# Rework of the feed-forward tail: in-place output rows, a deeper statistics pipeline, one store semaphore, and earlier second-norm work in the last attention group

A Trainium2 kernel in raw Bass, reviewed for correctness before it was run.

## The reference

~~~python
import numpy as np
import jax
import jax.numpy as jnp
def _softmax(x, axis=-1):
    return jax.nn.softmax(x, axis=axis)
def _gelu(x):
    return jax.nn.gelu(x, approximate=True)
def _silu(x):
    return jax.nn.silu(x)
def _sigmoid(x):
    return jax.nn.sigmoid(x)
def _layernorm(x, axis=-1, eps=1e-05):
    m = jnp.mean(x, axis=axis, keepdims=True)
    v = jnp.var(x, axis=axis, keepdims=True)
    return (x - m) / jnp.sqrt(v + eps)
def _scatter_add(tgt, idx, src, axis=0):
    return tgt.at[idx].add(src)
def _segment_sum(src, seg, n):
    return jax.ops.segment_sum(src, seg, n)
kernel_name = 'mk_sandwich_d1_jaxref_r8_5503b9'
def setup_inputs(seed: int=0):
    np.random.seed(seed)
    _w = jnp.asarray
    def _L0_attn_setup():
        import jax, jax.numpy as jnp
        import numpy as np
        from jax import lax
        BLOCK_LEN = 128
        NEG_INF = -1000000000.0
        key = jax.random.key(seed)
        ks = jax.random.split(key, 8)
        N, L, Dm = (2, 1024, 512)
        W, H, dh = (128, 16, 64)
        s = lambda fan: 1.0 / np.sqrt(fan)
        return {'inputs': jax.random.normal(ks[0], (N, L, Dm), jnp.float32), 'conv_w': jax.random.normal(ks[1], (3, Dm, 3 * W), jnp.float32) * s(3 * Dm), 'conv_b': jnp.zeros((3 * W,), jnp.float32), 'wq': jax.random.normal(ks[2], (W, H, dh), jnp.float32) * s(W), 'bq': jnp.zeros((H, dh), jnp.float32), 'wk': jax.random.normal(ks[3], (W, H, dh), jnp.float32) * s(W), 'bk': jnp.zeros((H, dh), jnp.float32), 'wv': jax.random.normal(ks[4], (W, H, dh), jnp.float32) * s(W), 'bv': jnp.zeros((H, dh), jnp.float32), 'wo': jax.random.normal(ks[5], (H, dh, W), jnp.float32) * s(H * dh), 'bo': jnp.zeros((W,), jnp.float32), 'proj_w': jax.random.normal(ks[6], (W, Dm), jnp.float32) * s(W), 'proj_b': jnp.zeros((Dm,), jnp.float32)}
    _L0_attn_in = _L0_attn_setup()
    def _L0_ffn_setup():
        import jax, jax.numpy as jnp
        import numpy as np
        IMAGE_START_POS = 34
        Q_START = IMAGE_START_POS + 72 + 1
        Q_END = -1
        LORA_ALPHA = 32
        LORA_RANK = 16
        SCALING = LORA_ALPHA / LORA_RANK
        key = jax.random.key(seed)
        ks = jax.random.split(key, 7)
        B_, S, D, O, E, R = (4, 256, 512, 512, 8, LORA_RANK)
        s = 0.02
        return {'x': jax.random.normal(ks[0], (B_, S, D), jnp.float32), 'W': jax.random.normal(ks[1], (O, D), jnp.float32) * s, 'b': jax.random.normal(ks[2], (O,), jnp.float32) * s, 'A': jax.random.normal(ks[3], (E, R, D), jnp.float32) * s, 'B': jax.random.normal(ks[4], (E, O, R), jnp.float32) * s, 'router_W': jax.random.normal(ks[5], (E, D), jnp.float32) * s, 'router_b': jax.random.normal(ks[6], (E,), jnp.float32) * s}
    _L0_ffn_in = _L0_ffn_setup()
    _d = {'L0_attn_inputs': _L0_attn_in['inputs'], 'L0_attn_conv_w': _L0_attn_in['conv_w'], 'L0_attn_conv_b': _L0_attn_in['conv_b'], 'L0_attn_wq': _L0_attn_in['wq'], 'L0_attn_bq': _L0_attn_in['bq'], 'L0_attn_wk': _L0_attn_in['wk'], 'L0_attn_bk': _L0_attn_in['bk'], 'L0_attn_wv': _L0_attn_in['wv'], 'L0_attn_bv': _L0_attn_in['bv'], 'L0_attn_wo': _L0_attn_in['wo'], 'L0_attn_bo': _L0_attn_in['bo'], 'L0_attn_proj_w': _L0_attn_in['proj_w'], 'L0_attn_proj_b': _L0_attn_in['proj_b'], 'L0_ffn_W': _L0_ffn_in['W'], 'L0_ffn_b': _L0_ffn_in['b'], 'L0_ffn_A': _L0_ffn_in['A'], 'L0_ffn_B': _L0_ffn_in['B'], 'L0_ffn_router_W': _L0_ffn_in['router_W'], 'L0_ffn_router_b': _L0_ffn_in['router_b']}
    _x0 = _d['L0_attn_inputs']
    _d['L0_attn_inputs'] = jax.random.normal(jax.random.fold_in(jax.random.key(seed), 1), (1, 2048, 512), dtype=_x0.dtype)
    del _x0
    return _d
def reference(L0_attn_inputs, L0_attn_conv_w, L0_attn_conv_b, L0_attn_wq, L0_attn_bq, L0_attn_wk, L0_attn_bk, L0_attn_wv, L0_attn_bv, L0_attn_wo, L0_attn_bo, L0_attn_proj_w, L0_attn_proj_b, L0_ffn_W, L0_ffn_b, L0_ffn_A, L0_ffn_B, L0_ffn_router_W, L0_ffn_router_b):
    def _L0_attn_ref(inputs, conv_w, conv_b, wq, bq, wk, bk, wv, bv, wo, bo, proj_w, proj_b):
        import jax, jax.numpy as jnp
        import numpy as np
        from jax import lax
        BLOCK_LEN = 128
        NEG_INF = -1000000000.0
        N, L, Dm = inputs.shape
        x = lax.conv_general_dilated(inputs, conv_w, window_strides=(1,), padding='SAME', dimension_numbers=('NWC', 'WIO', 'NWC')) + conv_b
        q, k, v = jnp.split(x, 3, axis=-1)
        W_ = q.shape[-1]
        nb = L // BLOCK_LEN
        q = q.reshape(N * nb, BLOCK_LEN, W_)
        k = k.reshape(N * nb, BLOCK_LEN, W_)
        v = v.reshape(N * nb, BLOCK_LEN, W_)
        dh = wq.shape[-1]
        qh = jnp.einsum('btd,dhe->bthe', q, wq) + bq
        kh = jnp.einsum('btd,dhe->bthe', k, wk) + bk
        vh = jnp.einsum('btd,dhe->bthe', v, wv) + bv
        scale = 1.0 / jnp.sqrt(jnp.asarray(dh, qh.dtype))
        scores = jnp.einsum('bqhe,bkhe->bhqk', qh * scale, kh)
        causal = jnp.tril(jnp.ones((BLOCK_LEN, BLOCK_LEN), bool))
        scores = jnp.where(causal, scores, NEG_INF)
        p = jax.nn.softmax(scores, axis=-1)
        o = jnp.einsum('bhqk,bkhe->bqhe', p, vh)
        o = jnp.einsum('bqhe,hed->bqd', o, wo) + bo
        o = o.reshape(N, L, W_)
        return o @ proj_w + proj_b
    def _L0_ffn_ref(x, W, b, A, B, router_W, router_b):
        import jax, jax.numpy as jnp
        import numpy as np
        IMAGE_START_POS = 34
        Q_START = IMAGE_START_POS + 72 + 1
        Q_END = -1
        LORA_ALPHA = 32
        LORA_RANK = 16
        SCALING = LORA_ALPHA / LORA_RANK
        x_q = x[:, Q_START:Q_END, :]
        q = x_q.mean(axis=1)
        logits = q @ router_W.T + router_b
        routing = jax.nn.softmax(logits, axis=-1)
        base = x @ W.T + b
        t = jnp.einsum('bsd,erd->bser', x, A)
        lora = jnp.einsum('bser,eor,be->bso', t, B, routing) * SCALING
        return base + lora
    x = L0_attn_inputs
    x = x + _layernorm(_L0_attn_ref(_layernorm(x, axis=-1), L0_attn_conv_w, L0_attn_conv_b, L0_attn_wq, L0_attn_bq, L0_attn_wk, L0_attn_bk, L0_attn_wv, L0_attn_bv, L0_attn_wo, L0_attn_bo, L0_attn_proj_w, L0_attn_proj_b), axis=-1)
    x = x + _layernorm(_L0_ffn_ref(_layernorm(x, axis=-1), L0_ffn_W, L0_ffn_b, L0_ffn_A, L0_ffn_B, L0_ffn_router_W, L0_ffn_router_b), axis=-1)
    return x
_drawn_inputs = setup_inputs
def setup_inputs(seed=0):
    import zlib
    import numpy as np
    out = dict(_drawn_inputs(seed))
    spreads = {'L0_attn_conv_b': (0.0, 0.1),
     'L0_attn_bq': (0.0, 0.1),
     'L0_attn_bk': (0.0, 2.0),
     'L0_attn_bv': (0.0, 0.1),
     'L0_attn_bo': (0.0, 0.1),
     'L0_attn_proj_b': (0.0, 0.1)}
    factors = {'L0_ffn_router_W': 8.0, 'L0_ffn_router_b': 64.0}
    for name, (base, spread) in spreads.items():
        noise = np.random.default_rng([zlib.crc32(name.encode()), seed]).standard_normal(out[name].shape)
        drawn = base * np.exp(spread * noise) if base else spread * noise
        out[name] = jnp.asarray(drawn.astype(out[name].dtype))
    for name, factor in factors.items():
        out[name] = (out[name] * factor).astype(out[name].dtype)
    return out
~~~

## The kernel before

This version passed the check below.

Parts that the change does not touch are left out, as marked.

~~~python
from contextlib import ExitStack
import concourse.bass as bass
from concourse import mybir
F32 = mybir.dt.float32
F32R = mybir.dt.float32r
BF16 = mybir.dt.bfloat16
ALU = mybir.AluOpType
ACT = mybir.ActivationFunctionType
AX_X = mybir.AxisListType.X
P = 128
EPS = 1e-5
MASKED = -1e9
LORA_SCALING = 2.0
Q_START, Q_END = 107, -1
def attention_ffn_sandwich(
    nc: bass.Bass, x: bass.AP, conv_w: bass.AP, conv_b: bass.AP,
    wq: bass.AP, bq: bass.AP, wk: bass.AP, bk: bass.AP, wv: bass.AP, bv: bass.AP,
    wo: bass.AP, bo: bass.AP, proj_w: bass.AP, proj_b: bass.AP,
    ffn_w: bass.AP, ffn_b: bass.AP, lora_a: bass.AP, lora_b: bass.AP,
    router_w: bass.AP, router_b: bass.AP, out: bass.AP,
):
    _, L, D = x.shape
    C, H, E = wq.shape
    TAPS = conv_w.shape[0]
    NE, R = lora_a.shape[:2]
    KT = D // P
    NBLK = L // P
    GB = 4
    GT = GB * P
    NG = NBLK // GB
    NP = H // 2
    NK = TAPS * KT
    NH = NK // 2
    SCALE = float(E) ** -0.5
# ... lines 35 to 39 left out
    with ExitStack() as ctx:
        def sb(name, shape, dt=F32, scope=ctx):
            return scope.enter_context(nc.sbuf_tensor(name, shape, dt))
        def bank(name):
            return ctx.enter_context(nc.psum_tensor(name, [P, 512], F32))
        def sem(name):
            return ctx.enter_context(nc.semaphore(name))
# ... lines 47 to 89 left out
        NB = 3 * NP + 3 + 1
# ... lines 91 to 112 left out
        S_BANK = [bank("scores0"), bank("scores1")]
        Q_BANK, K_BANK = bank("proj_q"), bank("proj_k")
        T_BANK = [bank("trans0"), bank("trans1")]
        V_BANK = bank("context")
        O_BANK = bank("attn_out")
        CONV_BANK = [Q_BANK, K_BANK, V_BANK]
        VH_BANK = [T_BANK[0], T_BANK[1], V_BANK]
        PJ_BANK = S_BANK
        x_first, x_rest, edge_in, small_in = sem("x_first"), sem("x_rest"), sem("edge_in"), sem("small_in")
        w_in = [sem(f"w_in{i}") for i in range(4)]
        ffn_in = sem("ffn_in")
        out_done = [sem(f"out_done{i}") for i in range(GB)]
        pool_const, dve_const, bias_done = sem("pool_const"), sem("dve_const"), sem("bias_done")
        bias_full = sem("bias_full")
        w_hi_done, w_split = sem("w_hi_done"), sem("w_split")
        edge_zero, edge_step, edge_n, edge_full = sem("edge_zero"), sem("edge_step"), sem("edge_n"), sem("edge_full")
        edge_hi_done, edge_split = sem("edge_hi_done"), sem("edge_split")
        edge_var, edge_rstd = sem("edge_var"), sem("edge_rstd")
        ln1_raw, ln1_stats, ln1_var, ln1_rstd = sem("ln1_raw"), sem("ln1_stats"), sem("ln1_var"), sem("ln1_rstd")
        xn_ready, xt_full, xt_hi_done, xt_split = sem("xn_ready"), sem("xt_full"), sem("xt_hi_done"), sem("xt_split")
        halo_done, conv_full, qkv_hi_done, qkv_split = sem("halo_done"), sem("conv_full"), sem("qkv_hi_done"), sem("qkv_split")
# ... lines 134 to 148 left out
        avg_step = sem("avg_step")
        sum_full, mean_ready, logit_full, route_step, lexp_ready = sem("sum_full"), sem("mean_ready"), sem("logit_full"), sem("route_step"), sem("lexp_ready")
        bs_ready, bs_hi_done, bs_split = sem("bs_ready"), sem("bs_hi_done"), sem("bs_split")
        x2_ready, x2_full, x2_hi_done, x2_split = sem("x2_ready"), sem("x2_full"), sem("x2_hi_done"), sem("x2_split")
        base_full, tt_full, tt_hi_done = sem("base_full"), sem("tt_full"), sem("tt_hi_done")
        base_free = sem("base_free")
        tt_split = sem("tt_split")
        y_scaled = sem("y_scaled")
        y_full, y_ready, y_raw, y_stats, y_var, y_rstd = sem("y_full"), sem("y_ready"), sem("y_raw"), sem("y_stats"), sem("y_var"), sem("y_rstd")
        yn_ready, res_ready = sem("yn_ready"), sem("res_ready")
        x2T_hi = xt_hi[:, :, 0:GT].rearrange("p k (s t) -> p s k t", s=2)
        x2T_lo = xt_lo[:, :, 0:GT].rearrange("p k (s t) -> p s k t", s=2)
        x2n = xn
        base = work
        tT_hi = wqk[:, 0:2, :].rearrange("p a n -> p (a n)")
        tT_lo = wqk[:, 2:4, :].rearrange("p a n -> p (a n)")
        aT_hi = ctx_hi[:, 0, :].rearrange("p (k c) -> p k c", k=KT)
        aT_lo = ctx_lo[:, 0, :].rearrange("p (k c) -> p k c", k=KT)
        bS_hi, bS_lo = ctx_hi[:, 1, :], ctx_lo[:, 1, :]
        colmean = pT[:, 0:KT, :]
        X2_BANK, BASE_BANK, TT_BANK, Y_BANK = T_BANK, [Q_BANK, K_BANK], V_BANK, S_BANK
        NJ = NBLK // 2
        FREE = NJ // 2
        FINISH = [(0, 0, 0, 2), (1, 1, 1, 1), (1, 1, 1, 2), (1, 1, 1, 2)]
        NY = GB
        def finish(j, place):
            done = sum(sum(f) for f in FINISH[:j - FREE]) + sum(FINISH[j - FREE][:place])
            return range(done, done + FINISH[j - FREE][place])
        def flat(t):
            return t[:, :, :].rearrange("p a n -> p (a n)")
        splits = [(flat(cw_hi)[:, i * 768:(i + 1) * 768], flat(cw_lo)[:, i * 768:(i + 1) * 768], 768, 1.0)
                  for i in range(NH)]
        splits += [(wq_hi[:, :], wq_lo[:, :], H * E, SCALE), (wk_hi[:, :], wk_lo[:, :], H * E, 1.0),
                   (wv_hi[:, :], wv_lo[:, :], H * E, 1.0), (flat(wo_hi), flat(wo_lo), NP * C, 1.0),
                   (pj_hi[:, :], pj_lo[:, :], D, 1.0)]
# ... lines 184 to 187 left out
        NW = len(splits)
        def landing(i):
            return vh[:, i % 4, 0:splits[i][2]]
        CH = [2, 0, 1]
        X_SLOTS = [3, 4, 5, 6]
        QK_AFTER = [1, 5]
        N_SMALL = 6
        N_FFN = KT + 5
        block = ctx.enter_context(nc.Block())
        @block.sync
        def _(sp):
            for b in range(GB):
                sp.dma_start(x1[:, b, :], xd[0, :, b, :]).then_inc(x_first, 16)
            sp.wait_ge(edge_zero, 1)
            for g in range(NG):
                if g > 0:
                    sp.dma_start(edge[2 * g:2 * g + 1, :], xrow[g * GT - 1:g * GT, :]).then_inc(edge_in, 16)
                if g < NG - 1:
                    sp.dma_start(edge[2 * g + 1:2 * g + 2, :], xrow[(g + 1) * GT:(g + 1) * GT + 1, :]).then_inc(edge_in, 16)
            for i in range(NW):
                if i >= 4:
                    sp.wait_ge(w_split, i - 3)
                src, kind = sources[i]
                dst = landing(i)
                if kind:
                    dst = dst.rearrange("p (t n) -> p t n", n=src.shape[2])
                sp.dma_start(dst, src).then_inc(w_in[i % 4], 16)
            for g in range(1, NG):
                sp.dma_start(x1[:, g * GB:(g + 1) * GB, :], xd[g]).then_inc(x_rest, 16)
            sp.wait_ge(conv_full, 3 * NG)
            sp.dma_start(w_raw[:, :, :], ffn_w.rearrange("(t p) d -> p t d", p=P)).then_inc(ffn_in, 16)
            for t in range(KT):
                sp.dma_start(b_raw[:, t, :, :], lora_b[:, t * P:(t + 1) * P, :].rearrange("e p r -> p e r")).then_inc(ffn_in, 16)
            sp.dma_start(a_raw[:, :], lora_a.rearrange("e r d -> (e r) d")).then_inc(ffn_in, 16)
            sp.dma_start(r_raw[:, :], router_w).then_inc(ffn_in, 16)
            sp.dma_start(r_bias[:, :], router_b.rearrange("(a e) -> a e", a=1).broadcast_to([P, NE])).then_inc(ffn_in, 16)
            sp.dma_start(y_bias[:, :], ffn_b.rearrange("(a e) -> a e", a=1).broadcast_to([P, D])).then_inc(ffn_in, 16)
            with sp.Fori(0, NBLK // NY) as i:
                for s in range(NY):
                    sp.wait_ge(res_ready, NY * i + (s + 1))
                    sp.dma_start(outd[bass.ds(NY * i + s, 1)].rearrange("n p d -> p (n d)"), rows[:, s, :]).then_inc(out_done[s], 16)
            for s in range(NY):
                sp.wait_ge(out_done[s], 16 * (NBLK // NY))
        def rsqrt_chain(pool, n, stats_sem, var_sem, done_sem, count, mv, ve, rs, half):
            pool.wait_ge(stats_sem, count)
            nc.gpsimd.tensor_tensor(ve, mv, eps_sb[0:ve.shape[0], 0:n], ALU.add).then_inc(var_sem, 1)
            pool.wait_ge(var_sem, count)
            nc.gpsimd.tensor_tensor(rs, ve, half, ALU.pow).then_inc(done_sem, 1)
        @block.gpsimd
        def _(pool):
            nc.gpsimd.memset(edge[:, :], 0.0).then_inc(edge_zero, 1)
            nc.gpsimd.memset(ident[:, :], 0.0).then_inc(pool_const, 1)
            nc.gpsimd.memset(neg_half[:, :], -0.5).then_inc(pool_const, 1)
            nc.gpsimd.memset(eps_sb[:, :], EPS).then_inc(pool_const, 1)
            pool.wait_ge(pool_const, 3)
            nc.gpsimd.affine_select(out=ident[:, :], in_=ident[:, :], compare_op=ALU.not_equal, fill=1.0,
                                    base=0, pattern=[[-1, P]], channel_multiplier=1).then_inc(pool_const, 1)
            rsqrt_chain(pool, GB, ln1_stats, ln1_var, ln1_rstd, 1, mv_1[:, :, 1], ve_1[:, :], rs_1[:, :], neg_half[:, :])
            rsqrt_chain(pool, 1, edge_n, edge_var, edge_rstd, 1, edge_mv[:, 1:2], edge_bn[:, 0:1], edge_bn[:, 1:2],
                        neg_half[0:2 * NG, 0:1])
            pool.wait_ge(pool_const, 4)
            nc.gpsimd.tensor_copy(ident16[:, :], ident[:, :]).then_inc(pool_const, 1)
            nc.gpsimd.memset(mask16[:, :], 0.0).then_inc(pool_const, 1)
            nc.gpsimd.memset(rowmask[:, :], 1.0).then_inc(pool_const, 1)
            pool.wait_ge(pool_const, 7)
            nc.gpsimd.affine_select(out=mask16[:, :].rearrange("p (a k) -> p a k", k=P),
# ... lines 254 to 256 left out
            nc.gpsimd.affine_select(out=rowmask[:, 0:1], in_=rowmask[:, 0:1], compare_op=ALU.is_ge, fill=0.0,
                                    base=-Q_START, pattern=[[0, 1]], channel_multiplier=1).then_inc(pool_const, 1)
            nc.gpsimd.affine_select(out=rowmask[:, NBLK - 1:NBLK], in_=rowmask[:, NBLK - 1:NBLK],
                                    compare_op=ALU.is_ge, fill=0.0, base=P - 1 + Q_END, pattern=[[0, 1]],
                                    channel_multiplier=-1).then_inc(pool_const, 1)
            def halo(g, at_edge):
                pool.wait_ge(edge_split, 1)
                for dst, src in ((xt_hi, edge_hi), (xt_lo, edge_lo)):
                    nc.gpsimd.tensor_copy(dst[:, :, 0:GT + 2:GT + 1], src[:, :, at_edge]).then_inc(halo_done, 1)
            halo(0, slice(0, 2))
            def x1_sums(g1, before):
                for b in range(GB):
                    pool.wait_ge(on_ready, before + (b + 1))
                    xb = x1[:, bass.ds(4 * g1 + b, 1), :].rearrange("p a d -> p (a d)")
                    nc.gpsimd.tensor_tensor(xb, xb, rows[:, b, :], ALU.add).then_inc(x1_ready, 1)
            def x1_scales(g1, n):
                rsqrt_chain(pool, GB, ln2_stats, ln2_var, ln2_rstd, n, mv_2[:, :, 1], ve_2[:, :],
                            rs_2[:, :], neg_half[:, :])
                pool.wait_ge(ln2_rstd, n)
                nc.gpsimd.tensor_tensor(avg_w[:, bass.ds(4 * g1, 4)], rs_2[:, :], rowmask[:, bass.ds(4 * g1, 4)],
                                        ALU.mult).then_inc(ln2_kept, 1)
                nc.gpsimd.tensor_copy(stats2[:, bass.ds(4 * g1, 4), 0], mv_2[:, :, 0]).then_inc(ln2_kept, 1)
                nc.gpsimd.tensor_copy(stats2[:, bass.ds(4 * g1, 4), 1], rs_2[:, :]).then_inc(ln2_kept, 1)
            def attn_scales(n):
                rsqrt_chain(pool, GB, lno_stats, lno_var, lno_rstd, n, mv_o[:, :, 1], ve_o[:, :],
                            rs_o[:, :], neg_half[:, :])
            def group(g, first, last):
# ... lines 284 to 286 left out
                for p in range(NP):
                    for h in range(2):
                        pool.wait_ge(rinv_ready, 16 * g + (2 * p + h + 1))
                        part = probs[:, p % 2, 4 * h:4 * h + 4, :]
                        nc.gpsimd.tensor_tensor(
                            part, part, rinv[:, p % 2, 4 * h:4 * h + 4].unsqueeze(2).broadcast_to([P, 4, P]),
                            ALU.mult).then_inc(pn_ready, 1)
                    if p == 0 and not first:
                        attn_scales(g)
# ... lines 296 to 309 left out
            pool.wait_ge(ln2_kept, 3 * NG)
            nc.gpsimd.tensor_tensor(avg_m[:, :], avg_w[:, :], stats2[:, :, 0], ALU.mult).then_inc(avg_step, 1)
            nc.gpsimd.memset(expert[:, :], 1.0).then_inc(exp_mark, 1)
            pool.wait_ge(exp_mark, 1)
            nc.gpsimd.affine_select(out=expert[:, :], in_=expert[:, :], compare_op=ALU.is_ge, fill=0.0, base=0,
                                    pattern=[[-R, NE]], channel_multiplier=1).then_inc(exp_mark, 1)
            pool.wait_ge(exp_mark, 2)
            nc.gpsimd.affine_select(out=expert[:, :], in_=expert[:, :], compare_op=ALU.is_ge, fill=0.0, base=R - 1,
                                    pattern=[[R, NE]], channel_multiplier=-1).then_inc(expert_ready, 1)
            def residual(n):
                pool.wait_ge(yn_ready, n + 1)
                nc.gpsimd.tensor_tensor(rows[:, n % NY, :], rows[:, n % NY, :], x1[:, n, :], ALU.add).then_inc(res_ready, 1)
            for n in range(NBLK):
                s = n % NY
                pool.wait_ge(y_stats, n + 1)
                nc.gpsimd.tensor_tensor(ve_o[:, s:s + 1], mv_o[:, s, 1:2], eps_sb[:, 0:1], ALU.add).then_inc(y_var, 1)
                pool.wait_ge(y_var, n + 1)
                nc.gpsimd.tensor_tensor(rs_o[:, s:s + 1], ve_o[:, s:s + 1], neg_half[:, s:s + 1], ALU.pow).then_inc(y_rstd, 1)
                if n > 0:
                    residual(n - 1)
            residual(NBLK - 1)
        @block.scalar
        def _(act):
            for n, src in enumerate((bq, bk, bv)):
                act.dma_start(bias_rows[n * NP:(n + 1) * NP, :], src.rearrange("(p two) e -> p (two e)", two=2)).then_inc(small_in, 16)
            act.dma_start(bias_rows[3 * NP:3 * NP + 3, :], conv_b.rearrange("(m p) -> m p", p=P)).then_inc(small_in, 16)
            act.dma_start(bias_rows[3 * NP + 3:NB, :], bo.rearrange("(a p) -> a p", a=1)).then_inc(small_in, 16)
            act.dma_start(pb_sb[:, :], proj_b.rearrange("(a e) -> a e", a=1).broadcast_to([P, D])).then_inc(small_in, 16)
            def split_hi(i):
                act.wait_ge(w_in[i % 4], 16 * (i // 4 + 1))
# ... lines 340 to 356 left out
            def evac_qk(g, p):
                act.wait_ge(q_full, 8 * g + (p + 1))
                nc.scalar.activation(qT[:, p % 2, :], Q_BANK[:, :], ACT.Identity, bias=bq_sc[:, p:p + 1]).then_inc(q_ready, 1)
                act.wait_ge(k_full, 8 * g + (p + 1))
                nc.scalar.activation(kT[:, p % 2, :], K_BANK[:, :], ACT.Identity, bias=bk_sb[:, p:p + 1]).then_inc(k_ready, 1)
            def exps(g, p, h):
                act.wait_ge(nmax_ready, 16 * g + (2 * p + h + 1))
# ... lines 364 to 370 left out
            def conv_hi(m, n):
                act.wait_ge(conv_full, n)
                nc.scalar.activation(qkv_hi[:, m, :], CONV_BANK[m][:, :], ACT.Identity,
                                     bias=conv_bias[:, CH[m]:CH[m] + 1]).then_inc(qkv_hi_done, 1)
            def context_hi(g, p):
                act.wait_ge(pv_full, 8 * g + (p + 1))
                if p >= 2:
                    act.wait_ge(o_used, (NP - 1) * g + (p - 1))
                nc.scalar.activation(ctx_hi[:, p % 2, :], V_BANK[:, :], ACT.Identity,
                                     bias=bv_sb[:, p:p + 1]).then_inc(ctx_hi_done, 1)
            def wT_hi_part(k):
                act.wait_ge(wT_full, k + 1)
                nc.scalar.activation(wT_hi[:, k, :], BASE_BANK[k % 2][:, :], ACT.Copy).then_inc(wT_hi_done, 1)
            def group(g, last):
# ... lines 385 to 410 left out
                act.wait_ge(oacc_full, g + 1)
                nc.scalar.activation(o_hi[:, :], O_BANK[:, :], ACT.Identity, bias=bo_sb[:, 0:1]).then_inc(o_hi_done, 1)
                if not last:
                    conv_hi(2, 3 * g + 6)
# ... lines 415 to 432 left out
                if j >= 2:
                    act.wait_ge(tt_full, j - 1)
                x2_hi(j, 0)
                x2_hi(j, 1)
            def tt_hi(j):
                act.wait_ge(tt_full, j + 1)
                nc.scalar.activation(tT_hi[:, 2 * j * P:2 * (j + 1) * P], TT_BANK[:, 0:2 * P], ACT.Copy).then_inc(tt_hi_done, 1)
            def y_norm(n):
                act.wait_ge(y_scaled, n + 1)
                nc.scalar.activation(rows[:, n % NY, :], rows[:, n % NY, :], ACT.Identity, bias=y_nmr[:, n % NY:n % NY + 1],
                                     scale=rs_o[:, n % NY:n % NY + 1]).then_inc(yn_ready, 1)
            x2_hi_pair(0)
            for j in range(NJ):
                if j < NJ - 1:
                    x2_hi_pair(j + 1)
                if j == FREE - 1:
                    tt_hi(j)
                    act.wait_ge(sum_full, 1)
                    nc.scalar.activation(colmean, O_BANK[:, :].rearrange("p (k t) -> p k t", k=KT), ACT.Copy,
# ... lines 452 to 454 left out
                    nc.scalar.activation(lexp[:, :], logit[:, :], ACT.Exp, bias=nlmax[:, 0:1],
                                         accum_out=lsum[:, 0:1]).then_inc(lexp_ready, 1)
                    act.wait_ge(bs_ready, 1)
                    nc.scalar.activation(bS_hi, bT[:, :], ACT.Copy).then_inc(bs_hi_done, 1)
                for place in range(4):
                    if place == 3 and j != FREE - 1:
                        tt_hi(j)
                    if j >= FREE:
                        for n in finish(j, place):
                            if n > 0:
                                y_norm(n - 1)
            y_norm(NBLK - 1)
        @block.vector
        def _(dve):
            nc.vector.memset(acc[:, :], 0.0).then_inc(acc_done, 1)
            nc.vector.memset(ones[:, :], 1.0).then_inc(dve_const, 1)
            def raw_waited(raw, count):
                count = count if type(count) is int else dve.to_reg(count)
                dve.wait_ge(dve_const, 1)
                dve.wait_ge(raw, count)
            def x_block(n):
                if type(n) is int:
                    return x1[:, n, :]
                return x1[:, bass.ds(n, 1), :].rearrange("p a d -> p (a d)")
            def aggregate(raw, mv, raw_sem, count, done):
                raw_waited(raw_sem, count)
                for b in range(GB):
                    last = nc.vector.bn_aggr(mv[:, b, :], raw[:, b, :])
                last.then_inc(done, 1)
            def ln1_statistics(gg):
                for b in range(GB):
                    nc.vector.bn_stats(raw_1[:, b, :], x_block(4 * gg + b)).then_inc(ln1_raw, 1)
                aggregate(raw_1, mv_1, ln1_raw, 4 * gg + GB, ln1_stats)
            def normed(gg, b, n_free):
# ... lines 489 to 491 left out
                nc.vector.tensor_scalar(xn[:, b % 2, :], x_block(4 * gg + b), mv_1[:, b, 0:1], rs_1[:, b:b + 1],
                                        ALU.subtract, ALU.mult).then_inc(xn_ready, 1)
            def xt_lo_part(n, b, bk):
                dve.wait_ge(xt_hi_done, n)
                nc.vector.tensor_tensor(xt_lo[:, :, 1 + b * P:1 + (b + 1) * P], bk[:, :].rearrange("p (k t) -> p k t", k=KT),
                                        xt_hi[:, :, 1 + b * P:1 + (b + 1) * P].bitcast(F32), ALU.subtract).then_inc(xt_split, 1)
            def split_lo(i):
                dve.wait_ge(w_hi_done, i + 1)
                nc.vector.scalar_tensor_tensor(out=splits[i][1], in0=landing(i), scalar=splits[i][3],
                                               in1=splits[i][0].bitcast(F32), op0=ALU.mult,
                                               op1=ALU.subtract).then_inc(w_split, 1)
            dve.wait_ge(x_first, 16 * GB)
            ln1_statistics(0)
            dve.wait_ge(edge_in, 16 * (2 * NG - 2))
            nc.vector.bn_stats(edge_bn[:, :], edge[:, :]).then_inc(edge_step, 1)
            dve.wait_ge(edge_step, 1)
            nc.vector.bn_aggr(edge_mv[:, :], edge_bn[:, :]).then_inc(edge_n, 1)
            for b in range(2):
                normed(0, b, None)
            dve.wait_ge(edge_rstd, 1)
            nc.vector.tensor_scalar(edge[:, :], edge[:, :], edge_mv[:, 0:1], edge_bn[:, 1:2],
                                    ALU.subtract, ALU.mult).then_inc(edge_step, 1)
            for b in range(GB):
                xt_lo_part(b + 1, b, T_BANK[b % 2])
# ... lines 516 to 519 left out
            nc.vector.tensor_tensor(edge_lo[:, :, :], V_BANK[:, 0:KT * 2 * NG].rearrange("p (k t) -> p k t", k=KT),
                                    edge_hi[:, :, :].bitcast(F32), ALU.subtract).then_inc(edge_split, 1)
            for i in range(GB, NW):
                split_lo(i)
# ... lines 524 to 526 left out
            def conv_lo(m, n):
                dve.wait_ge(qkv_hi_done, n)
                nc.vector.scalar_tensor_tensor(
                    out=qkv_lo[:, m, :], in0=CONV_BANK[m][:, :], scalar=conv_bias[:, CH[m]:CH[m] + 1],
                    in1=qkv_hi[:, m, :].bitcast(F32), op0=ALU.add, op1=ALU.subtract).then_inc(qkv_split, 1)
            def row_max(g, p, h):
                dve.wait_ge(s_full, 16 * g + (2 * p + h + 1))
# ... lines 534 to 538 left out
            def probs_back(g, p, h):
                dve.wait_ge(t_full, 16 * g + (2 * p + h + 1))
                nc.vector.tensor_copy(pT[:, 4 * h:4 * h + 4, :], T_BANK[h][:, :].rearrange("p (a k) -> p a k", a=4)
                                      ).then_inc(ptA_ready if h == 0 else ptB_ready, 1)
            def context_lo(g, p):
                dve.wait_ge(ctx_hi_done, 8 * g + (p + 1))
                nc.vector.scalar_tensor_tensor(out=ctx_lo[:, p % 2, :], in0=V_BANK[:, :], scalar=bv_sb[:, p:p + 1],
                                               in1=ctx_hi[:, p % 2, :].bitcast(F32), op0=ALU.add,
                                               op1=ALU.subtract).then_inc(ctx_split, 1)
            def attn_statistics(n):
                for b in range(GB):
                    nc.vector.bn_stats(raw_o[:, b, :], rows[:, b, :]).then_inc(lno_raw, 1)
                aggregate(raw_o, mv_o, lno_raw, 4 * n, lno_stats)
            def attn_norm(n):
                dve.wait_ge(lno_rstd, n)
                for b in range(GB):
                    nc.vector.tensor_scalar(rows[:, b, :], rows[:, b, :], mv_o[:, b, 0:1], rs_o[:, b:b + 1],
                                            ALU.subtract, ALU.mult).then_inc(on_ready, 1)
            def x1_statistics(n, before):
                for b in range(GB):
                    dve.wait_ge(x1_ready, before + (b + 1))
                    nc.vector.bn_stats(raw_2[:, b, :], x_block(before + b)).then_inc(ln2_raw, 1)
                aggregate(raw_2, mv_2, ln2_raw, 4 * n, ln2_stats)
            def x1_averaged(n, before):
                dve.wait_ge(ln2_kept, 3 * n)
                for b in range(GB):
                    dve.wait_ge(acc_done, before + (b + 1))
                    nc.vector.scalar_tensor_tensor(out=acc[:, :], in0=x_block(before + b), scalar=row_weight(before + b),
                                                   in1=acc[:, :], op0=ALU.mult, op1=ALU.add).then_inc(acc_done, 1)
            def row_weight(n):
                if type(n) is int:
                    return avg_w[:, n:n + 1]
                return avg_w[:, bass.ds(n, 1)]
            def wT_lo_part(k):
                dve.wait_ge(wT_hi_done, k + 1)
                nc.vector.tensor_tensor(wT_lo[:, k, :], BASE_BANK[k % 2][:, :], wT_hi[:, k, :].bitcast(F32),
                                        ALU.subtract).then_inc(base_free, 1)
            def group(g, first, last):
                for p in range(NP):
# ... lines 578 to 594 left out
                        x1_statistics(g, 4 * g - 4)
                    if p == 4 and not first:
                        x1_averaged(g, 4 * g - 4)
                    if not last and p + 1 in X_SLOTS:
                        b = X_SLOTS.index(p + 1)
                        normed(g + 1, b, 4 * g + (b + 3))
                    if not last and p in X_SLOTS:
                        b = X_SLOTS.index(p)
                        xt_lo_part(4 * g + (GB + b + 1), b, T_BANK[0])
                row_inv(g, NP - 1, 1)
                context_lo(g, NP - 2)
                if not last:
                    conv_lo(0, 3 * g + 4)
                else:
                    wT_lo_part(0)
                probs_back(g, NP - 1, 0)
                probs_back(g, NP - 1, 1)
                if last:
                    wT_lo_part(1)
# ... lines 614 to 619 left out
                nc.vector.scalar_tensor_tensor(out=o_lo[:, :], in0=O_BANK[:, :], scalar=bo_sb[:, 0:1],
                                               in1=o_hi[:, :].bitcast(F32), op0=ALU.add, op1=ALU.subtract).then_inc(o_split, 1)
                if not last:
                    conv_lo(2, 3 * g + 6)
                if last:
                    wT_lo_part(3)
                    dve.wait_ge(aT_hi_done, 1)
                    nc.vector.tensor_tensor(aT_lo[:, :, :], TT_BANK[:, :].rearrange("p (k c) -> p k c", k=KT),
                                            aT_hi[:, :, :].bitcast(F32), ALU.subtract).then_inc(tt_split, 1)
                    x2_norm(0)
                    x2_norm(1)
                if not first:
                    dve.wait_ge(x1_ready, 4 * g)
                for b in range(GB):
                    dve.wait_ge(pj_full, 4 * g + (b + 1))
                    nc.vector.tensor_tensor(rows[:, b, :], PJ_BANK[b % 2][:, :], pb_sb[:, :], ALU.add).then_inc(pj_evac, 1)
                dve.wait_ge(pj_evac, 4 * g + GB)
            def x2_norm(n):
                dve.wait_ge(ln2_kept, 3 * (n // GB + 1))
                if n >= 2:
                    dve.wait_ge(x2_full, n - 1)
                nc.vector.tensor_scalar(x2n[:, n % 2, :], x1[:, n, :], stats2[:, n, 0:1], stats2[:, n, 1:2],
                                        ALU.subtract, ALU.mult).then_inc(x2_ready, 1)
            for m in range(3):
                conv_lo(m, m + 1)
            group(0, True, False)
            with dve.Fori(1, NG - 1) as g:
                group(g, False, False)
            group(NG - 1, False, True)
            attn_statistics(NG)
            dve.wait_ge(ffn_in, 16 * N_FFN)
            def x2_lo(j, b):
                dve.wait_ge(x2_hi_done, 2 * j + b + 1)
                nc.vector.tensor_tensor(x2T_lo[:, j % 2, :, b * P:(b + 1) * P], X2_BANK[b][:, :].rearrange("p (k t) -> p k t", k=KT),
                                        x2T_hi[:, j % 2, :, b * P:(b + 1) * P].bitcast(F32), ALU.subtract).then_inc(x2_split, 1)
            def base_out(n):
                dve.wait_ge(base_full, n + 1)
                nc.vector.tensor_tensor(base[:, n, :], BASE_BANK[n % 2][:, :], y_bias[:, :], ALU.add).then_inc(base_free, 1)
            def tt_lo(j):
                dve.wait_ge(tt_hi_done, j + 1)
                t = slice(2 * j * P, 2 * (j + 1) * P)
                nc.vector.tensor_tensor(tT_lo[:, t], TT_BANK[:, 0:2 * P], tT_hi[:, t].bitcast(F32), ALU.subtract).then_inc(tt_split, 1)
            def y_statistics(n):
                s = n % NY
                dve.wait_ge(y_full, n + 1)
                if n >= NY:
                    dve.wait_ge(out_done[s], 16 * (n // NY))
                nc.vector.tensor_tensor(rows[:, s, :], Y_BANK[n % 2][:, :], base[:, n, :], ALU.add).then_inc(y_ready, 1)
                dve.wait_ge(y_ready, n + 1)
                nc.vector.bn_stats(raw_o[:, s, :], rows[:, s, :]).then_inc(y_raw, 1)
                raw_waited(y_raw, n + 1)
                nc.vector.bn_aggr(mv_o[:, s, :], raw_o[:, s, :]).then_inc(y_stats, 1)
            def y_scale(n):
                s = n % NY
                dve.wait_ge(y_rstd, n + 1)
                nc.vector.scalar_tensor_tensor(out=y_nmr[:, s:s + 1], in0=mv_o[:, s, 0:1], scalar=-1.0, in1=rs_o[:, s:s + 1],
                                               op0=ALU.mult, op1=ALU.mult).then_inc(y_scaled, 1)
            def router_sum():
                dve.wait_ge(avg_step, 1)
                nc.vector.tensor_reduce(avg_ms[:, :], avg_m[:, :], op=ALU.add, axis=AX_X).then_inc(avg_step, 1)
                dve.wait_ge(avg_step, 2)
                dve.wait_ge(acc_done, NBLK + 1)
                nc.vector.tensor_scalar(acc[:, :], acc[:, :], avg_ms[:, 0:1], None, ALU.subtract).then_inc(avg_step, 1)
            def router_softmax():
                dve.wait_ge(logit_full, 1)
                nc.vector.tensor_tensor(logit[:, :], O_BANK[:, 0:NE], r_bias[:, :], ALU.add).then_inc(route_step, 1)
                dve.wait_ge(route_step, 1)
                nc.vector.tensor_reduce(nlmax[:, :], logit[:, :], op=ALU.max, axis=AX_X, negate=True).then_inc(route_step, 1)
                dve.wait_ge(lexp_ready, 1)
                nc.vector.reciprocal(lrec[:, :], lsum[:, :]).then_inc(route_step, 1)
                dve.wait_ge(expert_ready, 1)
                nc.vector.tensor_tensor(lpick[:, :], lexp[:, :], expert[:, :], ALU.mult).then_inc(route_step, 1)
                dve.wait_ge(route_step, 4)
                nc.vector.tensor_reduce(route[:, :], lpick[:, :], op=ALU.add, axis=AX_X).then_inc(route_step, 1)
                dve.wait_ge(route_step, 5)
                nc.vector.tensor_scalar(route2[:, :], route[:, :], lrec[:, 0:1], LORA_SCALING, ALU.mult, ALU.mult).then_inc(route_step, 1)
                dve.wait_ge(route_step, 6)
                dve.wait_ge(bT_ready, 1)
                nc.vector.tensor_scalar(bT[:, :], bT[:, :], route2[:, 0:1], None, ALU.mult).then_inc(bs_ready, 1)
                dve.wait_ge(bs_hi_done, 1)
                nc.vector.tensor_tensor(bS_lo, bT[:, :], bS_hi.bitcast(F32), ALU.subtract).then_inc(bs_split, 1)
            x2_lo(0, 0)
            x2_lo(0, 1)
            x2_norm(2)
            x2_norm(3)
            for j in range(NJ):
                if j == 0:
                    attn_norm(NG)
                if j == 1:
                    x1_statistics(NG, 4 * NG - 4)
                if j < NJ - 1:
                    x2_lo(j + 1, 0)
                    x2_lo(j + 1, 1)
                if j < NJ - 2:
                    x2_norm(2 * j + 4)
# ... lines 715 to 718 left out
                if j == FREE:
                    router_softmax()
                for place in range(4):
                    if place in (1, 2):
                        base_out(2 * j + place - 1)
                    if place == 3:
                        tt_lo(j)
                    if j >= FREE:
                        for n in finish(j, place):
                            y_statistics(n)
                            if n > 0:
                                y_scale(n - 1)
            y_scale(NBLK - 1)
        @block.tensor
        def _(pe):
            def three(bank_ap, lhs_hi, lhs_lo, rhs_hi, rhs_lo, start, stop):
                nc.tensor.matmul(bank_ap, lhs_hi, rhs_hi, start=start, stop=False)
                nc.tensor.matmul(bank_ap, lhs_hi, rhs_lo, start=False, stop=False)
                return nc.tensor.matmul(bank_ap, lhs_lo, rhs_hi, start=False, stop=stop)
            def x_transposes(bk, b):
                for k in range(KT):
                    last = nc.tensor.transpose(bk[:, k * P:(k + 1) * P], xn[:, b % 2, k * P:(k + 1) * P], ident[:, :])
# ... lines 741 to 930 left out
            def lora_product(n):
# ... lines 932 to 935 left out
                if n >= 2:
                    pe.wait_ge(y_ready, n - 1)
                t = slice(n * P, (n + 1) * P)
                three(Y_BANK[n % 2][:, :], tT_hi[:, t], tT_lo[:, t], bS_hi, bS_lo, True, True).then_inc(y_full, 1)
# ... lines 940 to 972 left out
_INS = ['L0_attn_inputs', 'L0_attn_conv_w', 'L0_attn_conv_b', 'L0_attn_wq', 'L0_attn_bq', 'L0_attn_wk', 'L0_attn_bk',
        'L0_attn_wv', 'L0_attn_bv', 'L0_attn_wo', 'L0_attn_bo', 'L0_attn_proj_w', 'L0_attn_proj_b', 'L0_ffn_W',
        'L0_ffn_b', 'L0_ffn_A', 'L0_ffn_B', 'L0_ffn_router_W', 'L0_ffn_router_b']
_OUTS = [((1, 2048, 512), 'float32')]
def kernel(**inputs):
# ... lines 978 to 983 left out
    for name in _INS:
        a = _np.ascontiguousarray(inputs[name])
        arrays[f"in_{name}_dram"] = a
        args.append(nc.dram_tensor(f"in_{name}_dram", a.shape, _mybir.dt.from_np(a.dtype), kind="ExternalInput").ap())
    for i, (shape, dtype) in enumerate(_OUTS):
        dt = _mybir.dt.from_np(_np.dtype(dtype))
        args.append(nc.dram_tensor(f"out_{i}_dram", shape, dt, kind="ExternalOutput").ap())
# ... lines 991 to 994 left out
~~~

## The change

The final rows are now formed, normalised and stored in place in `base`, so the four-slot ring in `rows` and its wait for stores disappear. The DVE statistics are staggered by one row and the ACT normalisation and Pool residual by two rows. The last two rows are finished on DVE instead of going through ACT and Pool. The first two `x2_norm` calls move up inside the last attention group, and the last group's row statistics are spread around the first `x2_lo` work.

~~~diff
--- before.py
+++ after.py
@@ -120,9 +120,9 @@
         PJ_BANK = S_BANK
         x_first, x_rest, edge_in, small_in = sem("x_first"), sem("x_rest"), sem("edge_in"), sem("small_in")
         w_in = [sem(f"w_in{i}") for i in range(4)]
         ffn_in = sem("ffn_in")
-        out_done = [sem(f"out_done{i}") for i in range(GB)]
+        out_done = sem("out_done")
         pool_const, dve_const, bias_done = sem("pool_const"), sem("dve_const"), sem("bias_done")
         bias_full = sem("bias_full")
         w_hi_done, w_split = sem("w_hi_done"), sem("w_split")
         edge_zero, edge_step, edge_n, edge_full = sem("edge_zero"), sem("edge_step"), sem("edge_n"), sem("edge_full")
@@ -154,8 +154,9 @@
         base_free = sem("base_free")
         tt_split = sem("tt_split")
         y_scaled = sem("y_scaled")
         y_full, y_ready, y_raw, y_stats, y_var, y_rstd = sem("y_full"), sem("y_ready"), sem("y_raw"), sem("y_stats"), sem("y_var"), sem("y_rstd")
+        last_yn, last_res = sem("last_yn"), sem("last_res")
         yn_ready, res_ready = sem("yn_ready"), sem("res_ready")
         x2T_hi = xt_hi[:, :, 0:GT].rearrange("p k (s t) -> p s k t", s=2)
         x2T_lo = xt_lo[:, :, 0:GT].rearrange("p k (s t) -> p s k t", s=2)
         x2n = xn
@@ -170,8 +171,9 @@
         NJ = NBLK // 2
         FREE = NJ // 2
         FINISH = [(0, 0, 0, 2), (1, 1, 1, 1), (1, 1, 1, 2), (1, 1, 1, 2)]
         NY = GB
+        ON_POOL = NBLK - 2
         def finish(j, place):
             done = sum(sum(f) for f in FINISH[:j - FREE]) + sum(FINISH[j - FREE][:place])
             return range(done, done + FINISH[j - FREE][place])
         def flat(t):
@@ -221,14 +223,17 @@
             sp.dma_start(a_raw[:, :], lora_a.rearrange("e r d -> (e r) d")).then_inc(ffn_in, 16)
             sp.dma_start(r_raw[:, :], router_w).then_inc(ffn_in, 16)
             sp.dma_start(r_bias[:, :], router_b.rearrange("(a e) -> a e", a=1).broadcast_to([P, NE])).then_inc(ffn_in, 16)
             sp.dma_start(y_bias[:, :], ffn_b.rearrange("(a e) -> a e", a=1).broadcast_to([P, D])).then_inc(ffn_in, 16)
-            with sp.Fori(0, NBLK // NY) as i:
-                for s in range(NY):
-                    sp.wait_ge(res_ready, NY * i + (s + 1))
-                    sp.dma_start(outd[bass.ds(NY * i + s, 1)].rearrange("n p d -> p (n d)"), rows[:, s, :]).then_inc(out_done[s], 16)
-            for s in range(NY):
-                sp.wait_ge(out_done[s], 16 * (NBLK // NY))
+            def store(n):
+                sp.dma_start(outd[n], base[:, n, :]).then_inc(out_done, 16)
+            for n in range(ON_POOL):
+                sp.wait_ge(res_ready, n + 1)
+                store(n)
+            for n in range(ON_POOL, NBLK):
+                sp.wait_ge(last_res, n - ON_POOL + 1)
+                store(n)
+            sp.wait_ge(out_done, 16 * NBLK)
         def rsqrt_chain(pool, n, stats_sem, var_sem, done_sem, count, mv, ve, rs, half):
             pool.wait_ge(stats_sem, count)
             nc.gpsimd.tensor_tensor(ve, mv, eps_sb[0:ve.shape[0], 0:n], ALU.add).then_inc(var_sem, 1)
             pool.wait_ge(var_sem, count)
@@ -317,18 +322,17 @@
             nc.gpsimd.affine_select(out=expert[:, :], in_=expert[:, :], compare_op=ALU.is_ge, fill=0.0, base=R - 1,
                                     pattern=[[R, NE]], channel_multiplier=-1).then_inc(expert_ready, 1)
             def residual(n):
                 pool.wait_ge(yn_ready, n + 1)
-                nc.gpsimd.tensor_tensor(rows[:, n % NY, :], rows[:, n % NY, :], x1[:, n, :], ALU.add).then_inc(res_ready, 1)
+                nc.gpsimd.tensor_tensor(base[:, n, :], base[:, n, :], x1[:, n, :], ALU.add).then_inc(res_ready, 1)
             for n in range(NBLK):
                 s = n % NY
                 pool.wait_ge(y_stats, n + 1)
                 nc.gpsimd.tensor_tensor(ve_o[:, s:s + 1], mv_o[:, s, 1:2], eps_sb[:, 0:1], ALU.add).then_inc(y_var, 1)
                 pool.wait_ge(y_var, n + 1)
                 nc.gpsimd.tensor_tensor(rs_o[:, s:s + 1], ve_o[:, s:s + 1], neg_half[:, s:s + 1], ALU.pow).then_inc(y_rstd, 1)
-                if n > 0:
-                    residual(n - 1)
-            residual(NBLK - 1)
+                if 2 <= n < ON_POOL + 2:
+                    residual(n - 2)
         @block.scalar
         def _(act):
             for n, src in enumerate((bq, bk, bv)):
                 act.dma_start(bias_rows[n * NP:(n + 1) * NP, :], src.rearrange("(p two) e -> p (two e)", two=2)).then_inc(small_in, 16)
@@ -438,9 +442,9 @@
                 act.wait_ge(tt_full, j + 1)
                 nc.scalar.activation(tT_hi[:, 2 * j * P:2 * (j + 1) * P], TT_BANK[:, 0:2 * P], ACT.Copy).then_inc(tt_hi_done, 1)
             def y_norm(n):
                 act.wait_ge(y_scaled, n + 1)
-                nc.scalar.activation(rows[:, n % NY, :], rows[:, n % NY, :], ACT.Identity, bias=y_nmr[:, n % NY:n % NY + 1],
+                nc.scalar.activation(base[:, n, :], base[:, n, :], ACT.Identity, bias=y_nmr[:, n % NY:n % NY + 1],
                                      scale=rs_o[:, n % NY:n % NY + 1]).then_inc(yn_ready, 1)
             x2_hi_pair(0)
             for j in range(NJ):
                 if j < NJ - 1:
@@ -460,11 +464,10 @@
                     if place == 3 and j != FREE - 1:
                         tt_hi(j)
                     if j >= FREE:
                         for n in finish(j, place):
-                            if n > 0:
-                                y_norm(n - 1)
-            y_norm(NBLK - 1)
+                            if n >= 2:
+                                y_norm(n - 2)
         @block.vector
         def _(dve):
             nc.vector.memset(acc[:, :], 0.0).then_inc(acc_done, 1)
             nc.vector.memset(ones[:, :], 1.0).then_inc(dve_const, 1)
@@ -544,11 +547,13 @@
                 dve.wait_ge(ctx_hi_done, 8 * g + (p + 1))
                 nc.vector.scalar_tensor_tensor(out=ctx_lo[:, p % 2, :], in0=V_BANK[:, :], scalar=bv_sb[:, p:p + 1],
                                                in1=ctx_hi[:, p % 2, :].bitcast(F32), op0=ALU.add,
                                                op1=ALU.subtract).then_inc(ctx_split, 1)
+            def attn_row_statistics(b):
+                nc.vector.bn_stats(raw_o[:, b, :], rows[:, b, :]).then_inc(lno_raw, 1)
             def attn_statistics(n):
                 for b in range(GB):
-                    nc.vector.bn_stats(raw_o[:, b, :], rows[:, b, :]).then_inc(lno_raw, 1)
+                    attn_row_statistics(b)
                 aggregate(raw_o, mv_o, lno_raw, 4 * n, lno_stats)
             def attn_norm(n):
                 dve.wait_ge(lno_rstd, n)
                 for b in range(GB):
@@ -600,8 +605,11 @@
                         normed(g + 1, b, 4 * g + (b + 3))
                     if not last and p in X_SLOTS:
                         b = X_SLOTS.index(p)
                         xt_lo_part(4 * g + (GB + b + 1), b, T_BANK[0])
+                if last:
+                    x2_norm(0)
+                    x2_norm(1)
                 row_inv(g, NP - 1, 1)
                 context_lo(g, NP - 2)
                 if not last:
                     conv_lo(0, 3 * g + 4)
@@ -625,10 +633,8 @@
                     wT_lo_part(3)
                     dve.wait_ge(aT_hi_done, 1)
                     nc.vector.tensor_tensor(aT_lo[:, :, :], TT_BANK[:, :].rearrange("p (k c) -> p k c", k=KT),
                                             aT_hi[:, :, :].bitcast(F32), ALU.subtract).then_inc(tt_split, 1)
-                    x2_norm(0)
-                    x2_norm(1)
                 if not first:
                     dve.wait_ge(x1_ready, 4 * g)
                 for b in range(GB):
                     dve.wait_ge(pj_full, 4 * g + (b + 1))
@@ -645,9 +651,8 @@
             group(0, True, False)
             with dve.Fori(1, NG - 1) as g:
                 group(g, False, False)
             group(NG - 1, False, True)
-            attn_statistics(NG)
             dve.wait_ge(ffn_in, 16 * N_FFN)
             def x2_lo(j, b):
                 dve.wait_ge(x2_hi_done, 2 * j + b + 1)
                 nc.vector.tensor_tensor(x2T_lo[:, j % 2, :, b * P:(b + 1) * P], X2_BANK[b][:, :].rearrange("p (k t) -> p k t", k=KT),
@@ -658,18 +663,17 @@
             def tt_lo(j):
                 dve.wait_ge(tt_hi_done, j + 1)
                 t = slice(2 * j * P, 2 * (j + 1) * P)
                 nc.vector.tensor_tensor(tT_lo[:, t], TT_BANK[:, 0:2 * P], tT_hi[:, t].bitcast(F32), ALU.subtract).then_inc(tt_split, 1)
+            def y_sum(n):
+                dve.wait_ge(y_full, n + 1)
+                nc.vector.tensor_tensor(base[:, n, :], Y_BANK[n % 2][:, :], base[:, n, :], ALU.add).then_inc(y_ready, 1)
             def y_statistics(n):
-                s = n % NY
-                dve.wait_ge(y_full, n + 1)
-                if n >= NY:
-                    dve.wait_ge(out_done[s], 16 * (n // NY))
-                nc.vector.tensor_tensor(rows[:, s, :], Y_BANK[n % 2][:, :], base[:, n, :], ALU.add).then_inc(y_ready, 1)
                 dve.wait_ge(y_ready, n + 1)
-                nc.vector.bn_stats(raw_o[:, s, :], rows[:, s, :]).then_inc(y_raw, 1)
+                nc.vector.bn_stats(raw_o[:, n % NY, :], base[:, n, :]).then_inc(y_raw, 1)
+            def y_aggregate(n):
                 raw_waited(y_raw, n + 1)
-                nc.vector.bn_aggr(mv_o[:, s, :], raw_o[:, s, :]).then_inc(y_stats, 1)
+                nc.vector.bn_aggr(mv_o[:, n % NY, :], raw_o[:, n % NY, :]).then_inc(y_stats, 1)
             def y_scale(n):
                 s = n % NY
                 dve.wait_ge(y_rstd, n + 1)
                 nc.vector.scalar_tensor_tensor(out=y_nmr[:, s:s + 1], in0=mv_o[:, s, 0:1], scalar=-1.0, in1=rs_o[:, s:s + 1],
@@ -697,12 +701,17 @@
                 dve.wait_ge(bT_ready, 1)
                 nc.vector.tensor_scalar(bT[:, :], bT[:, :], route2[:, 0:1], None, ALU.mult).then_inc(bs_ready, 1)
                 dve.wait_ge(bs_hi_done, 1)
                 nc.vector.tensor_tensor(bS_lo, bT[:, :], bS_hi.bitcast(F32), ALU.subtract).then_inc(bs_split, 1)
+            attn_row_statistics(0)
+            attn_row_statistics(1)
             x2_lo(0, 0)
             x2_lo(0, 1)
             x2_norm(2)
             x2_norm(3)
+            attn_row_statistics(2)
+            attn_row_statistics(3)
+            aggregate(raw_o, mv_o, lno_raw, 4 * NG, lno_stats)
             for j in range(NJ):
                 if j == 0:
                     attn_norm(NG)
                 if j == 1:
@@ -724,12 +733,21 @@
                     if place == 3:
                         tt_lo(j)
                     if j >= FREE:
                         for n in finish(j, place):
+                            if n >= 2:
+                                y_scale(n - 2)
+                            y_sum(n)
+                            if n >= 1:
+                                y_aggregate(n - 1)
                             y_statistics(n)
-                            if n > 0:
-                                y_scale(n - 1)
-            y_scale(NBLK - 1)
+            y_aggregate(NBLK - 1)
+            for i, n in enumerate(range(ON_POOL, NBLK)):
+                dve.wait_ge(y_rstd, n + 1)
+                nc.vector.tensor_scalar(base[:, n, :], base[:, n, :], mv_o[:, n % NY, 0:1], rs_o[:, n % NY:n % NY + 1],
+                                        ALU.subtract, ALU.mult).then_inc(last_yn, 1)
+                dve.wait_ge(last_yn, i + 1)
+                nc.vector.tensor_tensor(base[:, n, :], base[:, n, :], x1[:, n, :], ALU.add).then_inc(last_res, 1)
         @block.tensor
         def _(pe):
             def three(bank_ap, lhs_hi, lhs_lo, rhs_hi, rhs_lo, start, stop):
                 nc.tensor.matmul(bank_ap, lhs_hi, rhs_hi, start=start, stop=False)
~~~

## The check

The check is the build for the chip, then a run in the instruction-level simulator with its race detector on. The run must end, and the outputs must be finite and agree with the reference within bounds. The ways it can end:

A. it passes
B. a data race: two accesses to the same memory (SBUF, PSUM or DRAM) that nothing orders, a PSUM bank conflict among them
C. a semaphore race: a wait that different increments can meet, or an increment or clear that is not ordered with a wait and can change what the wait sees
D. deadlock or hang: instructions wait on each other for ever, whether the build finds the cycle, the simulator stops, or the run times out
E. NaN or inf turns up in an output or on the way
F. wrong values: finite, but they differ from the reference by more than the check allows
G. a read of memory that was never written or still holds another tile's data, or an access out of bounds
H. the build refuses the kernel: no space, an operand or instruction that the hardware rules do not allow, or a check of the builder such as low-precision accumulation
I. the chip stops the program with an error

## The review, before the run

Sizes: NBLK = 16, NG = 4, NJ = 8, FREE = 4, NY = 4, ON_POOL = 14. FINISH sums to 2 + 4 + 5 + 5 = 16 rows.

**Counts.**
- `y_sum` and `y_statistics` run for 0..15. `y_aggregate(n - 1)` covers 0..14, and the trailing call does 15.
- `y_scale(n - 2)` and `y_norm(n - 2)` cover 0..13. Pool's `if 2 <= n < ON_POOL + 2` gives residuals 0..13.
- `res_ready` therefore ends at 14, and `last_yn` and `last_res` end at 2. SP waits for `res_ready` 1..14 and then `last_res` 1..2.
- `out_done` receives 16 × 16 = 256, and its only wait is for 256. No partial count is used, so sharing one semaphore among stores in flight is sound. The DMA page of the Trainium skill warns about intermediate values.

**`base[:, n, :]`.**
- The order is `base_out`, `y_sum`, `bn_stats`, `y_norm`, `residual`, store.
- `y_sum(n)` follows `base_out(n)` through the same `y_full` wait as the old read. The tightest case is row 15: `base_out(15)` at j = 7 place 2, `y_sum(15)` at place 3.
- `bn_stats` waits for `y_ready`.
- `y_norm(n)` waits for `y_scaled`, which lies behind `y_rstd`, `y_stats` and `y_raw`, so the statistics read is over.
- Pool waits for `yn_ready`. Each row has its own slot, so no store is overwritten.

**Four-slot rings at the longer lag.**
- `rs_o`: before `pow(n)`, Pool has run `residual(n - 3)`, so `y_norm(n - 3)` is complete. The slot's old reader, `y_norm(n - 4)`, is finished.
- `y_nmr`: `y_scale(n)` waits for that same `pow(n)`, which gives the same margin.
- `mv_o`: `y_aggregate(n)` runs in step n + 1 after `y_scale(n - 1)`. That wait covers Pool's and DVE's reads of row n - 4.
- `raw_o`: the aggregate of row n is proven done by step n + 2, and the slot is rewritten in step n + 4.
- Rows 14 and 15 use slots 2 and 3, which nothing rewrites.

**Last two rows.** The `y_rstd` waits of 15 and 16 also order the DVE's own `mv_o` write. `last_yn` separates the in-place scale from the add, and SP stores after `last_res`. The formula matches the ACT form.

**Deadlock.** DVE step n needs `pow(n - 2)`. That needs `y_aggregate(n - 2)` from step n - 1 and `residual(n - 5)`, hence `y_norm(n - 5)` in ACT step n - 3. All of these are earlier. `tt_lo(j)` at place 3 needs ACT's place 2, which needs only DVE's place 2. There is no cycle.

**Earlier `x2_norm(0)` and `x2_norm(1)`.** This deserves the least trust, because `x2_ready` now comes before the last `probs_back`, and the transposes that wait on it write the same `T_BANK`.
- In the old DVE order `aT_lo` came before `x2_norm(0)`. PE must therefore issue these transposes after the aT transposes, or the old version would hang.
- aT shares `V_BANK` with the context, and `aT_lo` follows `o_lo`. PE's aT transposes must therefore follow the p = 7 context product, which needs the `pT` halves signalled by `ptA_ready` and `ptB_ready`. `T_BANK` is thus evacuated before PE reuses it.
- The old `xn` readers ended before DVE's `xt_hi_done` wait of 16 in group 2.
- `ln2_kept` ≥ 3 is already covered by `x1_averaged` at p = 4, which waits for 9.

**Split attention statistics.** `rows` is guarded by the wait on `pj_evac`. `lno_raw` still reaches 16 before `aggregate`. Nothing that `x2_lo(0, ·)` or `x2_norm(2)` and `x2_norm(3)` wait for depends on `lno_stats`.

**Operands.** `y_sum` has one PSUM input, which the PSUM page of the Trainium skill allows. PE's `y_ready` wait of n - 1 still frees the Y bank. `outd[n]` and `base[:, n, :]` are both [128, 512]. The declaration of `work` is not shown. The code reads `base` without the `bitcast(F32)` it applies to float32r tensors, so it is most likely fp32, and the HWDGE store needs no cast.

Chances: A 86, B 5, C 2, D 2, E 0.5, F 2, G 0.5, H 1.5, I 0.5.

Forecast: A.

## The result

The version passed the check.

## Why

The version passed. The tail makes room for its longer pipeline by giving every row its own slot, and each ring of four is still refilled only after its last reader.

**Rows in `base`.** `y_sum(n)` reads and overwrites `base[:, n, :]`, which `base_out(n)` wrote. In DVE order, `base_out(2j + 1)` stands at place 2 and `tt_lo(j)` at place 3. The product for row n uses the `tT` columns that `tt_lo(n // 2)` completes, so `y_full` comes after `base_out(n)`. The next links are `dve.wait_ge(y_ready, n + 1)` before `bn_stats`, `act.wait_ge(y_scaled, n + 1)`, `pool.wait_ge(yn_ready, n + 1)` and SP's `res_ready` wait. No later row touches the slot, so the old `out_done[s]` wait had nothing left to protect. Dropping that wait while keeping the ring `rows[:, s, :]` would have let DVE overwrite a row still being stored.

**Rings of four.** Pool runs `pow(n)` after `residual(n - 3)`, which waited for `y_norm(n - 3)`. That frees `rs_o` and `y_nmr` of row n - 4. Up to row 14, `y_aggregate(n)` stands in step n + 1 after `y_scale(n - 1)`, whose `y_rstd` wait proves `pow(n - 1)`. That in turn follows `residual(n - 4)`, so the `mv_o` readers of row n - 4 are done. The same wait frees `ve_o`, since `pow(n - 4)` is finished by then. There is no `y_scale(14)`, so row 15 rests on the wait in `y_scale(13)`: it proves `pow(13)`, so Pool's reads of `mv_o` and `ve_o` for row 11 are over, and `y_scale(11)` stands before `y_aggregate(13)`, whose `y_stats` increment `pow(13)` needed.

**Order inside a DVE step.** Step n runs `y_scale(n - 2)`, `y_sum(n)`, `y_aggregate(n - 1)`, `y_statistics(n)`. With the old lag of one, `y_scale(n - 1)` at the head of the step would stand before `y_aggregate(n - 1)` in the same queue. It would wait for a `y_rstd` that only the later instruction can bring about, which is a hang. The lag of two avoids it, because `y_aggregate(n - 2)` was issued in step n - 1.

**One store semaphore.** Sixteen stores add 16 each, and the only wait is `sp.wait_ge(out_done, 16 * NBLK)`, that is 256. Only one set of increments reaches that value. A per-row wait on partial counts would have been ambiguous, since stores in flight can mix their increments. The DMA page of the Trainium skill describes exactly this case.

**Last two rows.** Pool stops at `residual(13)`, so `res_ready` ends at 14. DVE finishes rows 14 and 15 with `last_yn` and `last_res`, and SP waits for 1 and 2 on the latter. Raising `res_ready` from DVE as well would have given one count two unordered sources. The wait on `last_yn` also separates the in-place scale from the add that reads it.

**Earlier `x2_norm(0)` and `x2_norm(1)`.** `x2_ready` now rises before the last two `probs_back` calls read `T_BANK`. PE code is unchanged. In the old DVE order `aT_lo` stood before `x2_norm(0)`, and that version ran to its end. PE's wait for `x2_ready` must therefore follow the aT transposes. These fill `V_BANK`, which `aT_lo` reads only after `o_lo`, so they must follow the last context product. That product needs both `probs_back` results. A PE order that placed the x2 transposes ahead of the waits for those results could have raced on the bank.

**Not settled.** Apart from the `y_ready` wait, the PE waits are inferred from the earlier pass and from data needs, not read. No run with a part left out is shown, so the pass covers all the edits together. Every slip named here was not run. Whether the new schedule is faster was not run either.

## On a chip

No chip run is shown, so the accuracy of Pool's `pow` and of the float32r splits on silicon, and any gain in time, stay open. The PSUM page of the Trainium skill says that two engines in one bank and quadrant at once raise an error on the chip, so the order on `T_BANK` that is inferred for PE matters there too.

## The review in hindsight

The forecast was right. The deciding step was to treat each lag as a reuse distance and walk back from the refill to the last reader, as in "before `pow(n)`, Pool has run `residual(n - 3)`, so `y_norm(n - 3)` is complete". The second was the bank argument: "PE must therefore issue these transposes after the aT transposes, or the old version would hang" uses the earlier pass as evidence about PE's order.

Three gaps are real but small. For `mv_o` the review relies on `y_scale(n - 1)` for every row, but there is no `y_scale(14)`, and row 15 rests on `y_scale(13)`. The review never lists `ve_o`, which is also a ring of four. It is safe through the `y_rstd` wait of `y_scale(n - 1)`, or of `y_scale(13)` for row 15, which comes before the `y_stats` increment that lets Pool refill the slot.

For `base` it says that `y_sum(n)` follows `base_out(n)` "through the same `y_full` wait as the old read" and gives the tightest row. It does not name the link that makes `y_full` late enough, which is `tt_lo` after both `base_out` calls in DVE order.

## What to carry to other kernels

When a pipeline's lag grows, recompute for every ring which earlier row's reader must be finished before the refill, and find the wait that proves it. Check too that no queue waits for a result whose producer stands later in the same queue.
For one semaphore shared by several DMAs in flight, check that every wait on it is for the full total; intermediate counts do not say which transfer has landed.
When a producer moves earlier, look for the consumer's other conditions, because its former lateness may have been what protected a shared bank.
